# A change to a kernel

A Trainium2 kernel in raw Bass. Each change is traced through the code before it is run; then its result is given, and at the end why.

## The kernel

This version passes the check below. Parts that the changes do not touch are left out, as marked.

~~~python
from contextlib import ExitStack
import concourse.bass as bass
from concourse import mybir
F32 = mybir.dt.float32
BF16 = mybir.dt.bfloat16
I32 = mybir.dt.int32
ALU = mybir.AluOpType
ACT = mybir.ActivationFunctionType
AX_X = mybir.AxisListType.X
P = 128
T = 26
W = 112
R = 32
# ... lines 14 to 29 stand in the diff
    return CHUNKS[first][0], sum(CHUNKS[last])
def need(eng, sem, count):
    if not isinstance(count, int) or count > 0:
        eng.wait_ge(sem, count)
def opening(k):
    return isinstance(k, int) and k == 0
def repeat(eng, n, body):
# ... lines 37 to 40 left out
def phases(eng, iters, start, body):
    body(0, 0)
    for lo, hi, late in ((1, start, 0), (start, min(start + 1, iters), 1), (start + 1, iters, 2)):
        if lo < hi:
            with eng.Fori(lo, hi) as k:
                body(k, late)
class Marks:
    def __init__(self, sem, *names):
        self.sem, self.names = sem, names
    def of(self, ins):
        ins.then_inc(self.sem, 1)
# ... lines 52 to 63 stand in the diff
        for q in range(width):
            beside(k, late, q)
            for lag, stage in plan:
                if q >= lag:
                    stage(k, q - lag)
                elif not opening(k):
# ... lines 70 to 77 stand in the diff
                stage(iters - 1, width + q - lag)
def chunk(q):
    t0, nt = CHUNKS[q % NC_]
    return q // NC_, q % NC_, t0, nt
def gnn_kernel(nc, a, out):
    NPAD, C = a["x_rows"].shape
    N = a["nodes"]
    E = a["edges"]
    S = slabs_of(E)
    ITERS = S // U
    STEP = NODE_TILES * P
    STEPS = NPAD // STEP
    TILES = NPAD // P
    EPAD = S * T * P
    C1 = C + 1
    D = a["ea_nat"].shape[0]
    KW = a["w_hid0"].shape[0]
# ... lines 95 to 101 stand in the diff
    with ctx:
        def sb(name, shape, dt=F32, where=ctx):
            return where.enter_context(nc.sbuf_tensor(name, shape, dt))
        stage = [0]
        def pools(where, **banks):
            stage[0] += 1
            return {n: [where.enter_context(nc.psum_tensor(f"ps{stage[0]}_{n}{i}", [P, 512], F32)) for i in range(k)]
                    for n, k in banks.items()}
        class Sems(dict):
            def __init__(self, where, block):
                self.where, self.block = where, block
            def __missing__(self, n):
                self[n] = self.where.enter_context(nc.semaphore(f"{self.block}_{n}"))
                return self[n]
        sums = sb("sums", [C1, NPAD])
        rel = sb("rel", [P, S * T])
        head_i = sb("head_i", [1, HEADS], I32)
        base_i = sb("base_i", [1, S], I32)
        base_all = sb("base_all", [P, S])
        fits = sb("fits", [1, 1], I32)
        ident = sb("ident", [P, P])
        node_row = sb("node_row", [P, P])
        first = sb("first", [P, TILES])
# ... lines 125 to 129 left out
        w_hid1 = sb("w_hid1", [KE + 1, C + R], BF16)
        w_e0 = sb("w_e0", [C1, C])
# ... lines 132 to 152 left out
        q_rows = nc.dram_tensor("q_rows", (NPAD, C), F32, kind="Internal").ap()
        w_parts = nc.dram_tensor("w_parts", (4, EPAD), BF16, kind="Internal").ap()
        ea_parts = nc.dram_tensor("ea_parts", (3 * D + 1, EPAD), BF16, kind="Internal").ap()
        nf_rows = nc.dram_tensor("nf_rows", (NPAD, C), F32, kind="Internal").ap()
        w_hid0_rows = nc.dram_tensor("w_hid0_rows", (KW, C), BF16, kind="Internal").ap()
        near = nc.dram_tensor("near", (S, T * P), BF16, kind="Internal").ap()
        def chain(eng, sem):
            count = [0]
            def go(ins):
                count[0] += 1
                ins.then_inc(sem, 1)
                return count[0]
            def done():
                eng.wait_ge(sem, count[0])
# ... lines 167 to 174 left out
        with ExitStack() as st:
# ... lines 176 to 185 left out
            due = sb("due", [1, S], F32, st)
# ... lines 187 to 197 left out
            block = st.enter_context(nc.Block())
            @block.sync
            def _(sp):
# ... lines 201 to 212 left out
            def _(act):
                act.dma_start(w_parts[3:4, :], a["is_edge"]).then_inc(s["ones"], 16)
                act.dma_start(ea_parts[3 * D:3 * D + 1, :], a["is_edge"]).then_inc(s["ones"], 16)
                act.wait_ge(s["ones"], 32)
            @block.tensor
            def _(pe):
# ... lines 219 to 223 left out
            def _(v):
# ... lines 225 to 256 left out
                v.wait_ge(s["near"], 16)
# ... lines 258 to 262 left out
                v.tensor_copy(near_b[:], near_f[:]).then_inc(s["near"], 16)
# ... lines 264 to 276 left out
        def edge_pass(name, table, y=None, split_edges=False, stats=False, last=False):
            K = KE + 1 if last else KW
            HC = C + R if last else C
            M = C1 if last else C
            with ExitStack() as st:
# ... lines 282 to 288 stand in the diff
                part0 = [sb(f"{name}_part0_{i}", [P, CH * C1], BF16, st) for i in range(NC_)]
                part1 = [sb(f"{name}_part1_{i}", [P, CH * C1], BF16, st) for i in range(2)]
                part2 = [sb(f"{name}_part2_{i}", [P, CH * C1], BF16, st) for i in range(2)]
                hot = [sb(f"{name}_hot{i}", [P, CH * P], BF16, st) for i in range(2)]
# ... lines 293 to 299 stand in the diff
                    tot = sb("tot", [P, 2 * C], F32, st)
                    mom = sb("mom", [P, 2 * C], F32, st)
                    var = sb("var", [P, C], F32, st)
# ... lines 303 to 309 stand in the diff
                    xs = sb("xs", [P, NODE_TILES * C], F32, st)
                    xt = sb("xt", [C1, STEP], F32, st)
                    parts_y = sb("parts_y", [P, NODE_TILES * 6], F32, st)
                    mv_y = sb("mv_y", [P, NODE_TILES * 2], F32, st)
                    rstd = sb("rstd", [P, NODE_TILES], F32, st)
                    shift = sb("shift", [P, NODE_TILES], F32, st)
                    nf = sb("nf", [P, NODE_TILES * C], F32, st)
# ... lines 317 to 322 left out
                if split_edges:
# ... lines 324 to 331 left out
                    hid_p = [sb(f"hid_p{i}", [KE, C], BF16, st) for i in range(3)]
                    hid_t = sb("hid_t", [KE, C], F32, st)
                    tail_f = sb("tail_f", [KE + 1, R], F32, st)
                    hid_loads = [(hid_f[0], a["w_hid0"]), (hid_f[1], a["w_hid1"]), (pick[0], a["pick0"]),
                                 (pick[1], a["pick1"]), (tail_f, a["tail"])]
                ps = pools(st, hid=2, pre=2, win=2, **(dict(feat=1, node=1) if stats else dict(f=1, tot=1) if last else dict(node=1)))
                s = Sems(st, name)
# ... lines 339 to 370 stand in the diff
                    act.wait_ge(s["hid"], n + 1)
                    need(act, s["pre"], free)
                    act.activation(hid[b][0:C, 0:nt * P], ps["hid"][b][0:C, 0:nt * P], ACT.Relu).then_inc(s["rhid"], 1)
                def relu_features(act, q, b, n, free):
                    nt = CHUNKS[q % NC_][1]
                    act.wait_ge(s["f"], n + 1)
                    need(act, s["bn"], free)
                    act.activation(feat[b][:, 0:nt * P], ps["feat"][0][0:C, 0:nt * P], ACT.Relu).then_inc(s["rf"], 1)
                def tiles_of(x, nt, stride):
                    return x[:].rearrange("p (t c) -> p t c", c=stride)[:, 0:nt, 0:C]
                def relu_message(act, j, q, b, n, free, part_free):
                    t0, nt = CHUNKS[q % NC_]
                    m3 = got[j][:, t0 * C:(t0 + nt) * C].rearrange("p (t c) -> p t c", c=C)
                    act.wait_ge(s["add"], n + 1)
# ... lines 385 to 387 left out
                    act.activation(tiles_of(part0[q % NC_], nt, C1), m3, ACT.Relu).then_inc(s["part0"], 1)
                def subtract_first(v, q, b, n, free):
                    nt = CHUNKS[q % NC_][1]
                    v.wait_ge(s["part0"], n + 1)
# ... lines 392 to 394 left out
                def second_part(act, q, b, n, free):
# ... lines 396 to 398 left out
                    act.copy(tiles_of(part1[b], nt, C1), tiles_of(rem[b], nt, C)).then_inc(s["part1"], 1)
                def third_part(v, q, b, n, free):
                    nt = CHUNKS[q % NC_][1]
                    v.wait_ge(s["part1"], n + 1)
                    need(v, s["seg"], free)
                    v.tensor_tensor(tiles_of(part2[b], nt, C1), tiles_of(rem[b], nt, C), tiles_of(part1[b], nt, C1),
                                    ALU.subtract).then_inc(s["part2"], 1)
                def sum_window(pe, bank, hot_b, width, parts, t, start, stop):
                    for i, part in enumerate(parts):
                        mm = pe.matmul(bank[0:M, 0:width], part[:, t * C1:t * C1 + M], hot_b[:, t * width:(t + 1) * width],
                                       start=start and i == 0, stop=stop and i == 2)
                    return mm
# ... lines 411 to 415 left out
                def batch_statistics(v, slab, q, b, n):
# ... lines 417 to 421 left out
                    v.bn_stats(parts[:, c * 6:(c + 1) * 6], feat[b][:, 0:nt * P]).then_inc(s["bn"], 1)
                    if c == NC_ - 1:
# ... lines 424 to 426 left out
                        v.bn_aggr(mv1[:], parts[:]).then_inc(s["flush"], 1)
                        v.wait_ge(s["flush"], slab + 1)
                        v.tensor_copy(slab_mv[:, bass.ds(slab * 2, 2)], mv1[:]).then_inc(s["keep"], 1)
                def add_gathered(v, j, q, b, n, inc=True):
                    t0, nt = CHUNKS[q % NC_]
                    v.wait_ge(s["pre"], n + 1)
                    at = got[j][:, t0 * C:(t0 + nt) * C]
                    ins = v.tensor_tensor(at, at, ps["pre"][b][:, 0:nt * C], ALU.add)
                    return ins.then_inc(s["add"], 1) if inc else ins
                def add_squares(v, q, b, n):
# ... lines 437 to 439 left out
                    v.tensor_tensor(sumsq[:, 0:nt * C], sumsq[:, 0:nt * C], sq[b][:, 0:nt * C], ALU.add).then_inc(s["sumsq"], 1)
                def prepare(v):
# ... lines 442 to 451 left out
                        go(v.memset(none[:], -3e38))
                        go(v.memset(zeros[:], 0.0))
                        for x in acc:
                            go(v.memset(x[:], 0.0))
                        done()
# ... lines 457 to 464 stand in the diff
                        v.wait_ge(s["wf"], 16)
                        split(go, done, v, w_f[:], [x[:] for x in w_p])
                        go(v.memset(w_hid1[:], 0.0))
                        go(v.memset(sums[C:C1, :], 0.0))
                        v.wait_ge(s["hf"], 16 * len(hid_loads))
                        for x, m, to in ((hid_f[0], pick[0], w_hid0[:]), (hid_f[1], pick[1], w_hid1[0:KE, 0:C])):
                            K = x.shape[0]
# ... lines 472 to 483 left out
                    v.sem_inc(s["step"], 1)
# ... lines 485 to 504 left out
                def norm_nodes(v):
# ... lines 506 to 518 left out
                    v.wait_ge(s["root"], 1)
                    go(v.reciprocal(var[:], var[:]))
                    done()
                    go(v.tensor_tensor(node_g[:], var[:], gb_node[:, 0:C], ALU.mult))
                    done()
                    go(v.tensor_tensor(var[:], mom[:, 0:C], node_g[:], ALU.mult))
# ... lines 525 to 531 stand in the diff
                on_dve = Marks(s["n_dve"], *(("rows",) if split_edges else ("scaled", "added") if last else
                                             ("y", "stat0", "stat1", "aggr0", "aggr1", "recip", "shift", "x0", "x1",
                                              "nf0", "nf1", "acc0", "acc1")))
                def node_cols(i):
                    return bass.ds(i * STEP, STEP)
                def node_y(i):
                    return y[:, bass.ds(i * (NODE_TILES * C), NODE_TILES * C)]
# ... lines 539 to 541 left out
                def load_features(sp, i):
                    sp.wait_ge(s["step"], i + 1)
                    sp.nop(nofuse=True)
                    sp.dma_start(nf_in[:].rearrange("p (t c) -> p t c", c=C),
                                 nf_rows[node_cols(i), :].rearrange("(t p) c -> p t c", p=P)).then_inc(s["n_in"], 16)
                def first_layer(i):
                    nc.tensor.wait_ge(s["step"], i + 1)
# ... lines 549 to 553 left out
                def turn_cols(i):
                    on_act.wait(nc.tensor, "sums", i)
                    for t in range(NODE_TILES):
                        mm = nc.tensor.transpose(ps["node"][0][:, t * C:(t + 1) * C], cols[:, t * P:(t + 1) * P], ident[0:C, 0:C])
                    on_pe.of(mm)
                def second_rows(i):
                    on_act.wait(nc.tensor, "z", i)
                    for t in range(NODE_TILES):
                        mm = nc.tensor.matmul(ps["node"][0][:, t * C:(t + 1) * C], z[:, t * P:(t + 1) * P], w_conv[l][1][:],
                                              start=True, stop=True)
                    on_pe.of(mm)
                def turn_x2(i):
                    on_dve.wait(nc.tensor, "x1", i)
                    for t in range(NODE_TILES):
                        mm = nc.tensor.transpose(ps["node"][0][0:C, t * P:(t + 1) * P], xs[:, t * C:(t + 1) * C], ident[:])
                    on_pe.of(mm)
                def message_products(i):
                    on_act.wait(nc.tensor, "xt", i)
                    for t in range(NODE_TILES):
                        mm = nc.tensor.matmul(ps["node"][0][:, t * 2 * C:(t + 1) * 2 * C], xt[:, t * P:(t + 1) * P],
                                              w_wide[:, 0:2 * C], start=True, stop=True)
                    on_pe.of(mm)
                def node_products(i):
                    on_act.wait(nc.tensor, "pq", i)
                    for t in range(NODE_TILES):
                        mm = nc.tensor.matmul(ps["node"][0][:, t * C:(t + 1) * C], xt[:, t * P:(t + 1) * P],
                                              w_wide[:, 2 * C:3 * C], start=True, stop=True)
                    on_pe.of(mm)
                def relu_z(i):
                    on_pe.wait(nc.scalar, "a", i)
                    on_act.of(nc.scalar.activation(z[0:C, :], ps["node"][0][0:C, 0:STEP], ACT.Relu, bias=b_conv[l][0][:]))
                def clear_sums(i):
# ... lines 586 to 594 left out
                def root_y(i):
                    on_dve.wait(nc.scalar, "aggr1", i)
                    on_act.of(nc.scalar.activation(rstd[:], mv_y[:].rearrange("p (t m) -> p m t", m=2)[:, 1, :], ACT.Sqrt, bias=eps[:]))
                def copy_x2(i):
# ... lines 599 to 602 left out
                def store_pq(i):
# ... lines 604 to 610 left out
                def square_nf(i):
# ... lines 612 to 615 left out
                def copy_rows(i):
                    on_pe.wait(nc.vector, "turn", i)
                    on_dve.of(nc.vector.tensor_copy(rows_out[:], ps["node"][0][:, 0:NODE_TILES * C]))
                def residual(i):
# ... lines 620 to 631 left out
                def layer_norm(i):
# ... lines 633 to 642 left out
                def relu_nf(i):
# ... lines 644 to 648 left out
                def add_nf(i):
# ... lines 650 to 654 left out
                def end_step(i):
# ... lines 656 to 658 left out
                    v.sem_inc(s["step"], 1)
                def add_features(i):
                    v = nc.vector
                    v.wait_ge(s["n_in"], 16 * (i + 1))
                    at = nf_in[:].rearrange("p (t c) -> p t c", c=C)
                    on_dve.of(v.tensor_tensor(at, at, node_g[:].unsqueeze(1).to_broadcast([P, NODE_TILES, C]), ALU.mult))
                    on_dve.wait(v, "scaled", i)
                    on_dve.of(v.tensor_tensor(node_y(i), node_y(i), nf_in[:], ALU.add))
                    on_dve.wait(v, "added", i)
                    v.sem_inc(s["step"], 1)
                def node_stages(eng):
                    if last:
                        return [(3, add_features)] if eng is nc.vector else []
                    if split_edges:
                        return {nc.tensor: [(4, first_layer), (6, second_cols), (8, turn_cols)],
                                nc.scalar: [(5, relu_z), (7, relu_cols), (10, store_h1)],
                                nc.vector: [(9, copy_rows), (13, end_step)]}[eng]
                    return {nc.tensor: [(4, first_layer), (6, second_rows), (10, turn_x2), (12, message_products), (Q, node_products)],
                            nc.scalar: [(5, relu_z), (5, clear_sums), (8, root_y), (11, copy_x2), (13, store_pq), (Q + 2, square_nf)],
                            nc.vector: [(7, residual), (9, layer_norm), (Q + 1, relu_nf), (Q + 3, add_nf), (Q + 3, end_step)]}[eng]
                def node_steps(eng, lo, summed):
                    if eng is nc.sync:
                        if last:
                            if lo < STEPS:
                                with eng.Fori(lo, STEPS) as i:
                                    load_features(eng, i)
                        return
                    if eng is nc.gpsimd:
                        return
                    stages = node_stages(eng)
                    if eng is nc.tensor and not last:
                        for sem, count in summed:
                            eng.wait_ge(sem, count)
                        eng.nop(nofuse=True)
                    if stages and lo < STEPS:
                        with eng.Fori(lo, STEPS) as i:
# ... lines 695 to 720 stand in the diff
                        if split_edges:
                            load_piece(sp, k)
# ... lines 723 to 728 stand in the diff
                        if split_edges:
                            store_parts(sp, k)
                    phases(sp, ITERS, START, body)
                    if split_edges:
                        sp.wait_ge(s["init"], 1)
                        sp.dma_start(w_hid0_rows, w_hid0[:]).then_inc(s["whid"], 16)
                        sp.wait_ge(s["whid"], 16)
                        sp.wait_ge(s["eout"], 48 * ITERS)
                def load_piece(sp, k):
# ... lines 738 to 740 left out
                    sp.dma_start(e_f[:].rearrange("p (d i) -> p d i", d=D),
                                 a["ea_nat"][:, :, bass.ds(k * PIECE, PIECE)].rearrange("d p i -> p d i")).then_inc(s["ef"], 16)
# ... lines 743 to 761 left out
                def gpsimd_windows(gp):
                    def body(k):
                        for j in range(U):
                            for g, (_, end) in enumerate(GROUPS):
                                if not opening(k):
                                    gp.wait_ge(s["part0"], Q * (k - 1) + NC_ * j + end + 1)
                                if g == 0:
                                    gp.wait_ge(s[f"idx{j}"], 16 * (k + 1))
                                gp.nop(nofuse=True)
                                for t in range(*group_tiles(g)):
                                    gp.indirect_dma_start(got[j][:, t * C:(t + 1) * C], None, table,
                                                          bass.IndirectOffsetOnAxis(idx[j][:, t:t + 1], 0)
                                                          ).then_inc(s[f"got{j}{g}"], 16)
                    repeat(gp, ITERS, body)
# ... lines 776 to 788 stand in the diff
                        need(pe, s["add"], left(k, q))
# ... lines 790 to 813 stand in the diff
                    plan = [(0, lambda k, q: relu_hidden(act, q, q % 2, Q * k + q, left(k, q)))]
                    if stats:
                        plan += [(0, lambda k, q: relu_features(act, q, q % 2, Q * k + q, left(k, q)))]
                    def message(k, q):
                        part_free = Q * k + q - NC_ + 1
                        relu_message(act, chunk(q)[0], q, q % 2, Q * k + q, left(k, q), part_free)
# ... lines 820 to 824 left out
                def vector_windows(v):
                    def near_rows(k, q):
                        nt = chunk(q)[3]
                        v.wait_ge(s["hid"], Q * k + q + 1)
                        need(v, s["pre"], left(k, q))
                        v.tensor_scalar(hid[q % 2][C:C + R, 0:nt * P], ps["hid"][q % 2][C:C + R, 0:nt * P],
                                        0.0, None, ALU.is_equal).then_inc(s["hot_t"], 1)
                    def add_window(k, q):
                        j, c, _, _ = chunk(q)
# ... lines 834 to 843 stand in the diff
                        v.tensor_tensor(hot[q % 2][:, 0:nt * W].rearrange("p (t w) -> p t w", w=W),
                                        node_row[:, 0:W].unsqueeze(1).to_broadcast([P, nt, W]),
                                        rel[:, bass.ds((k * U + j) * T + t0, nt)].unsqueeze(2).to_broadcast([P, nt, W]),
                                        ALU.is_equal).then_inc(s["hot"], 1)
                    def add_rows(k, q):
                        j, c, _, _ = chunk(q)
                        for g, (start, _) in enumerate(GROUPS):
                            if c == start:
                                t0, t1 = group_tiles(g)
                                v.wait_ge(s[f"got{j}{g}"], 16 * (t1 - t0) * (k + 1))
                        add_gathered(v, j, q, q % 2, Q * k + q)
# ... lines 855 to 864 stand in the diff
                             (4, add_window), (2, one_hot)]
                    if stats:
                        plan += [(0, lambda k, q: batch_statistics(v, k * U + chunk(q)[0], q, q % 2, Q * k + q))]
                    plan += [(1, add_rows)]
                    if last:
                        plan += [(2, lambda k, q: add_squares(v, q, q % 2, Q * k + q))]
# ... lines 871 to 873 left out
                def sync_general(sp):
                    if split_edges:
# ... lines 876 to 883 left out
                        sp.wait_ge(s["eout"], 48 * ITERS)
                    def body(k):
                        if not opening(k):
                            sp.wait_ge(s["slab"], k)
# ... lines 888 to 891 left out
                def gpsimd_general(gp):
                    def body(k):
# ... lines 894 to 898 left out
                        for t in range(T):
                            gp.indirect_dma_start(got[0][:, t * C:(t + 1) * C], None, table,
                                                  bass.IndirectOffsetOnAxis(idx[0][:, t:t + 1], 0)).then_inc(s["got00"], 16)
                            if last:
                                gp.indirect_dma_start(got[1][:, t * C:(t + 1) * C], None, q_rows,
                                                      bass.IndirectOffsetOnAxis(q_idx[:, t:t + 1], 0)).then_inc(s["got10"], 16)
                    repeat(gp, S, body)
                def tensor_general(pe):
                    def body(k):
                        pe.wait_ge(s["row0"], ROWS * (k + 1))
                        if stats:
                            pe.wait_ge(s["srow0"], 48 * (k + 1))
                        for c, (t0, nt) in enumerate(CHUNKS):
# ... lines 912 to 917 left out
                            for t in range(nt):
                                mm = pe.matmul(ps["pre"][0][:, t * C:(t + 1) * C], hid[0][0:C if last else C1, t * P:(t + 1) * P],
                                               (w_e1 if last else w_e0)[:], start=True, stop=True)
                            mm.then_inc(s["pre"], 1)
                            pe.wait_ge(s["part2"], n + 1)
                            pe.nop(nofuse=True)
                            with pe.Fori(0, NW) as w:
                                pe.wait_ge(s["hot"], n * NW + w + 1)
                                for t in range(nt):
                                    mm = sum_window(pe, ps["win"][0], hot[0], P, (part0[c], part1[0], part2[0]), t,
                                                    t == 0, t == nt - 1)
                                mm.then_inc(s["win1"], 1)
# ... lines 930 to 943 left out
                def vector_general(v):
                    if split_edges:
                        repeat(v, ITERS, lambda k: split_piece(v, k))
                    def body(k):
                        need(v, s["slab"], k)
                        v.tensor_scalar(dst[:], rel[:, bass.ds(k * T, T)], base_all[:, bass.ds(k, 1)], None,
                                        ALU.add).then_inc(s["dst"], 1)
# ... lines 951 to 953 left out
                        for c, (t0, nt) in enumerate(CHUNKS):
                            n = k * NC_ + c
                            if last:
                                v.wait_ge(s["hid"], n + 1)
# ... lines 958 to 960 left out
                            if c == 0:
                                v.wait_ge(s["got00"], 16 * T * (k + 1))
                            if last:
                                if c == 0:
                                    v.wait_ge(s["got10"], 16 * T * (k + 1))
                                at = got[0][:, t0 * C:(t0 + nt) * C]
                                v.tensor_tensor(at, at, got[1][:, t0 * C:(t0 + nt) * C], ALU.add).then_inc(s["qadd"], 1)
                                v.wait_ge(s["qadd"], 2 * n + 1)
                                at3 = at.rearrange("p (t c) -> p t c", c=C)
                                v.tensor_tensor(at3, at3, c_all[:].unsqueeze(1).to_broadcast([P, nt, C]), ALU.add).then_inc(s["qadd"], 1)
# ... lines 971 to 974 left out
                            with v.Fori(0, NW) as w:
# ... lines 976 to 978 left out
                                v.tensor_tensor(hot[0][:, 0:nt * P].rearrange("p (t w) -> p t w", w=P),
                                                node_row[:].unsqueeze(1).to_broadcast([P, nt, P]),
                                                off[:, 0:nt].unsqueeze(2).to_broadcast([P, nt, P]),
                                                ALU.is_equal).then_inc(s["hot"], 1)
                                v.wait_ge(s["win1"], n * NW + w + 1)
                                at = sums[0:M, bass.ds(w * P, P)]
                                v.tensor_tensor(at, at, ps["win"][0][0:M, 0:P], ALU.add).then_inc(s["win0"], 1)
                                v.wait_ge(s["win0"], n * NW + w + 1)
                            if last:
                                add_squares(v, c, 0, n)
                        v.drain().then_inc(s["slab"], 1)
                    repeat(v, S, body)
                def both(eng, windows, general):
# ... lines 992 to 998 stand in the diff
                @block.sync
                def _(sp):
                    if split_edges:
                        sp.dma_start(w_f[:], a["w_nat"].rearrange("o p i -> (o p) i")).then_inc(s["wf"], 16)
                        for to, src in hid_loads:
                            sp.dma_start(to[:], src).then_inc(s["hf"], 16)
# ... lines 1005 to 1010 left out
                    if stats:
                        sp.wait_ge(s["step"], STEPS + 1)
                        sp.dma_start(p_rows[NPAD - 1:NPAD, :], none[:]).then_inc(s["pad"], 16)
                        sp.wait_ge(s["pad"], 16)
                @block.gpsimd
                def _(gp):
                    both(gp, gpsimd_windows, gpsimd_general)
                @block.tensor
                def _(pe):
# ... lines 1020 to 1031 left out
                def _(act):
# ... lines 1033 to 1044 left out
                def _(v):
                    prepare(v)
                    both(v, vector_windows, vector_general)
        def moments(v, ready, count, sem, k, y, parts, some, mv):
            n = UN * NODE_TILES
            v.wait_ge(ready, count)
            need(v, sem, (2 * n + 1) * k)
            for t in range(n):
                v.bn_stats(parts[:, t * 6:(t + 1) * 6], y[:, bass.ds((k * n + t) * C, C)]).then_inc(sem, 1)
            v.wait_ge(sem, (2 * n + 1) * k + n)
            v.nop(nofuse=True)
            for t in range(n):
                v.bn_aggr(some[:, 2 * t:2 * t + 2], parts[:, t * 6:(t + 1) * 6]).then_inc(sem, 1)
            v.wait_ge(sem, (2 * n + 1) * k + 2 * n)
            v.tensor_copy(mv[:, bass.ds(k * n * 2, n * 2)], some[:]).then_inc(sem, 1)
        def root(act, sem, mv, rstd):
            act.activation(rstd[:], mv[:].rearrange("p (t m) -> p m t", m=2)[:, 1, :], ACT.Sqrt, bias=eps[:]).then_inc(sem, 1)
        def scales(v, go, done, sem, mv, rstd, shift):
            v.wait_ge(sem, 1)
# ... lines 1064 to 1083 left out
        def finish(y, mv):
            with ExitStack() as st:
# ... lines 1086 to 1089 left out
                parts = sb("o_parts", [P, UN * NODE_TILES * 6], F32, st)
# ... lines 1091 to 1093 left out
                block = st.enter_context(nc.Block())
                n = UN * NODE_TILES
                iters = STEPS // UN
                @block.tensor
                def _(pe):
                    def add_up(k, q):
                        pe.wait_ge(s["sum"], UN * k + q + 1)
                        need(pe, s["y"], UN * k + q - 1)
                        for t in range(NODE_TILES):
                            mm = pe.matmul(ps["y"][q % 2][:, t * C:(t + 1) * C], part[q % 2][:, t * P:(t + 1) * P], w_fin[:],
                                           start=True, stop=True)
                        mm.then_inc(s["pe"], 1)
                    for i in range(CH):
                        mm = pe.matmul(ps["sq"][0][0:C, 0:1], sumsq[:, i * C:(i + 1) * C], ones[:, 0:1],
# ... lines 1108 to 1115 left out
                def _(act):
# ... lines 1117 to 1119 left out
                    def normalize(k):
                        for t in range(1, n, 2):
                            tile = k * n + t
                            at = y[:, bass.ds(tile * C, C)]
# ... lines 1124 to 1134 left out
                def _(v):
                    def add_products(k, q):
                        v.wait_ge(s["pe"], UN * k + q + 1)
                        at = y[:, bass.ds((k * UN + q) * NODE_TILES * C, NODE_TILES * C)]
# ... lines 1139 to 1141 left out
                    def normalize(k):
                        for t in range(0, n, 2):
                            tile = k * n + t
                            at = y[:, bass.ds(tile * C, C)]
                            v.tensor_scalar(at, at, rstd[:, bass.ds(tile, 1)], shift[:, bass.ds(tile, 1)],
                                            ALU.mult, ALU.add).then_inc(s["n0"], 1)
# ... lines 1148 to 1171 left out
                def _(sp):
                    def store(k):
# ... lines 1174 to 1176 left out
                        sp.dma_start(out[bass.ds(k * n * P, n * P), :].rearrange("(t p) c -> p t c", p=P),
                                     y[:, bass.ds(k * n * C, n * C)].rearrange("p (t c) -> p t c", c=C)).then_inc(s["out"], 16)
                    repeat(sp, iters, store)
                    sp.wait_ge(s["out"], 16 * iters)
# ... lines 1181 to 1185 left out
def kernel(x, src, dst, edge_attr_4, edge_weight1, **w):
# ... lines 1187 to 1189 left out
    N, C = x.shape
    E = src.shape[0]
    S = slabs_of(E)
    EPAD = S * T * P
    NPAD = -(-N // (UN * NODE_TILES * P)) * UN * NODE_TILES * P
# ... lines 1195 to 1198 left out
    def row(v):
        return np.asarray(v).reshape(1, -1)
    def col(v):
        return np.asarray(v).reshape(-1, 1)
    def parts_of(W, b):
        return np.tile(np.concatenate([W, W, W, b]), (3, 1))
    D = edge_attr_4.shape[1]
    rows = padded(x, NPAD, 0)
# ... lines 1207 to 1214 stand in the diff
    W_msg = np.asarray(w["L1_gnn_W_msg"])
    zero = np.zeros((1, C), f32)
    arrays = {
        "x_rows": rows,
        "x_tiles": rows.reshape(-1, P, C).transpose(1, 0, 2).reshape(P, -1),
        "x_cols": rows.T,
# ... lines 1221 to 1230 left out
        "node_row": np.tile(np.arange(P, dtype=f32), (P, 1)),
        "is_node": (np.arange(NPAD) < N).astype(f32).reshape(-1, P).T,
        "first": np.tile(np.arange(0, NPAD, P, dtype=f32), (P, 1)),
# ... lines 1234 to 1258 left out
~~~

## The check

Each version is built for the chip and then run in the instruction-level simulator with its race detector on. The run must end, and the outputs must be finite and agree with the reference within bounds. A version can fail by a data race, a semaphore race, a deadlock, NaN or inf, wrong values, a read of memory that it has not written, or a refusal by the build. The simulator fills memory that was never written with NaN and refuses most reads of bytes that still belong to an earlier tile. The race detector takes semaphore waits and drains, with what follows from them, as order. Queue order serves between TensorE's matmuls and transposes, except in the row-tile case below; on another engine it does not order a compute instruction's write after an earlier compute instruction's read, whatever the distance. It also counts as data races, when nothing orders them, two engines on one PSUM bank and 32-partition quadrant, reads included; two matmuls from different row tiles of one tiling mode into one bank and quadrant; and two Pool instructions in which different Q7 cores both read or both write the same 16 partitions, the cores being counted from each operand's start partition. A wait on an engine's compute instruction covers its earlier compute instructions. Most reads of SBUF or PSUM bytes last written under another tensor's name are refused, padding included.

## Change 1, to the kernel above

~~~diff
--- before.py
+++ after.py
@@ -14,16 +14,19 @@
 CH = 4
 CHUNKS = [(t, min(CH, T - t)) for t in range(0, T, CH)]
 NC_ = len(CHUNKS)
-U = 2
+U = 4
+HALF = 2
 Q = U * NC_
+QH = HALF * NC_
 NODE_TILES = 2
 UN = 10
 EPS = 1e-5
 def slabs_of(edges):
     return -(-edges // (T * P * U)) * U
 def inner_steps(n, npad, slabs):
-    iters, step = slabs // U, NODE_TILES * P
-    return max(min((n * (iters - 1) // iters - P) // step, npad // step, iters - 1), 0)
+    halves, step = slabs // HALF, NODE_TILES * P
+    steps = min((n * (halves - 1) // halves - P) // step, npad // step, halves - 1)
+    return max(steps // (U // HALF) * (U // HALF), 0)
 GROUPS = [(0, (NC_ + 1) // 2 - 1), ((NC_ + 1) // 2, NC_ - 1)]
 def group_tiles(g):
     first, last = GROUPS[g]
@@ -52,12 +55,15 @@
     def wait(self, eng, name, i):
         eng.wait_ge(self.sem, len(self.names) * i + self.names.index(name) + 1)
 def staged(eng, iters, width, plan, ahead=None, start=None, side=()):
+    parts = U // HALF
+    half = width // parts
     def beside(k, late, q):
+        h, at = q // half, q % half
         for place, stage in side:
-            if late > 0 and place == q:
-                stage(k - start)
-            if late > 1 and place == q + width:
-                stage(k - start - 1)
+            if late > 0 and place == at:
+                stage((k - start) * parts + h)
+            if (late > 1 or (late and h)) and place == at + half:
+                stage((k - start) * parts + h - 1)
     def body(k, late):
         if ahead:
             ahead(k)
@@ -70,8 +76,8 @@
                     stage(k - 1, q - lag + width)
     phases(eng, iters, iters if start is None else start, body)
     for place, stage in side:
-        if place >= width and start < iters:
-            stage(iters - 1 - start)
+        if place >= half and start < iters:
+            stage((iters - start) * parts - 1)
     for q in range(max(lag for lag, _ in plan)):
         for lag, stage in plan:
             if q < lag:
@@ -95,7 +101,8 @@
     KE = a["w_hid1"].shape[0]
     HEADS = S * NC_
     COLS = EPAD // P
-    FIRST = ITERS - inner_steps(N, NPAD, S)
+    PAIRS = U // HALF
+    FIRST = ITERS - inner_steps(N, NPAD, S) // PAIRS
     PIECE = COLS // ITERS
     assert STEPS % UN == 0 and COLS % ITERS == 0 and S <= P and N < NPAD and C + R <= P
     ctx = ExitStack()
@@ -282,7 +289,7 @@
                 idx = [sb(f"{name}_idx{j}", [P, T], I32, st) for j in range(U)]
                 got = [sb(f"{name}_got{j}", [P, T * C], F32, st) for j in range(U)]
                 AT = 64 if stats else 0
-                row = [sb(f"{name}_row{j}", [AT + K, T * P], BF16, st) for j in range(U)]
+                row = [sb(f"{name}_row{r}", [AT + K, T * P], BF16, st) for r in range(HALF)]
                 hid = [sb(f"{name}_hid{i}", [P, CH * P], F32, st) for i in range(2)]
                 msg = [sb(f"{name}_msg{i}", [P, CH * C], F32, st) for i in range(2)]
                 rem = [sb(f"{name}_rem{i}", [P, CH * C], F32, st) for i in range(2)]
@@ -293,7 +300,7 @@
                 dst = sb(f"{name}_dst", [P, T], F32, st)
                 off = sb(f"{name}_off", [P, CH], F32, st)
                 if last:
-                    w_q = [sb(f"{name}_w_q{j}", [P, NC_ * C], F32, st) for j in range(U)]
+                    w_q = [sb(f"{name}_w_q{r}", [P, NC_ * C], F32, st) for r in range(HALF)]
                     sq = [sb(f"{name}_sq{i}", [P, CH * C], F32, st) for i in range(2)]
                     spread = sb("spread", [C, P], F32, st)
                     slab_sq = sb("slab_sq", [C, S], F32, st)
@@ -303,7 +310,7 @@
                     nf_in = sb("nf_in", [P, NODE_TILES * C], F32, st)
                     q_idx = sb(f"{name}_q_idx", [P, T], I32, st)
                 if stats:
-                    srow = [row[j][0:KE, :] for j in range(U)]
+                    srow = [row[r][0:KE, :] for r in range(HALF)]
                     feat = [sb(f"{name}_feat{i}", [C, CH * P], F32, st) for i in range(2)]
                     parts = sb(f"{name}_parts", [C, NC_ * 6], F32, st)
                     mv1 = sb(f"{name}_mv1", [C, 2], F32, st)
@@ -339,32 +346,34 @@
                 block = st.enter_context(nc.Block())
                 def left(k, q):
                     return Q * k + q - 1
-                def load_rows(sp, j, slab):
+                def turn(k, j):
+                    return PAIRS * k + j // HALF
+                def load_rows(sp, r, slab):
                     src, n = (ea_parts, 3 * D + 1) if last else (w_parts, 4)
                     at = bass.ds(slab * (T * P), T * P)
                     for i in range(3):
-                        sp.dma_start(row[j][AT + i * n:AT + (i + 1) * n, :], src[:, at]).then_inc(s[f"row{j}"], 16)
+                        sp.dma_start(row[r][AT + i * n:AT + (i + 1) * n, :], src[:, at]).then_inc(s[f"row{r}"], 16)
                     if last:
-                        sp.dma_start(row[j][KE:KE + 1, :], near[bass.ds(slab, 1), :]).then_inc(s[f"row{j}"], 16)
+                        sp.dma_start(row[r][KE:KE + 1, :], near[bass.ds(slab, 1), :]).then_inc(s[f"row{r}"], 16)
                     if stats:
                         for i in range(3):
                             n = 3 * D + 1
-                            sp.dma_start(srow[j][i * n:(i + 1) * n, :], ea_parts[:, at]).then_inc(s[f"srow{j}"], 16)
+                            sp.dma_start(srow[r][i * n:(i + 1) * n, :], ea_parts[:, at]).then_inc(s[f"srow{r}"], 16)
                 ROWS = 16 * (4 if last else 3)
                 def load_idx(sp, j, slab):
                     sp.dma_start(idx[j][:], a["src_t"][bass.ds(slab, 1)].rearrange("s p t -> (s p) t")).then_inc(s[f"idx{j}"], 16)
                 w_hid = w_hid1 if last else w_hid0_at if stats else w_hid0
-                def hidden(pe, j, q, b, n, free):
+                def hidden(pe, r, q, b, n, free):
                     t0, nt = CHUNKS[q % NC_]
                     need(pe, s["rhid"], free)
                     if last:
                         need(pe, s["hot_t"], free)
-                    pe.matmul(ps["hid"][b][0:HC, 0:nt * P], w_hid[:], row[j][AT:AT + K, t0 * P:(t0 + nt) * P],
+                    pe.matmul(ps["hid"][b][0:HC, 0:nt * P], w_hid[:], row[r][AT:AT + K, t0 * P:(t0 + nt) * P],
                               start=True, stop=True).then_inc(s["hid"], 1)
-                def features(pe, j, q, b, n, free):
+                def features(pe, r, q, b, n, free):
                     t0, nt = CHUNKS[q % NC_]
                     need(pe, s["rf"], n)
-                    pe.matmul(ps["feat"][0][0:C, 0:nt * P], w_hid1[0:KE, 0:C], srow[j][:, t0 * P:(t0 + nt) * P],
+                    pe.matmul(ps["feat"][0][0:C, 0:nt * P], w_hid1[0:KE, 0:C], srow[r][:, t0 * P:(t0 + nt) * P],
                               start=True, stop=True).then_inc(s["f"], 1)
                 def relu_hidden(act, q, b, n, free):
                     nt = CHUNKS[q % NC_][1]
@@ -457,8 +466,8 @@
                     if last:
                         fold_edges(v)
                         norm_nodes(v)
-                        for j in range(U):
-                            v.tensor_copy(w_q[j][0:C, :].rearrange("p (k c) -> p k c", c=C),
+                        for r in range(HALF):
+                            v.tensor_copy(w_q[r][0:C, :].rearrange("p (k c) -> p k c", c=C),
                                           w_e1[:].unsqueeze(1).to_broadcast([C, NC_, C]))
                     if split_edges:
                         go, done = chain(v, s["wcut"])
@@ -525,7 +534,7 @@
                     done()
                     go(v.tensor_tensor(node_b[:], gb_node[:, C:2 * C], var[:], ALU.subtract))
                     done()
-                START = max(1, ITERS - STEPS) if last else FIRST
+                START = max(1, ITERS - STEPS // PAIRS) if last else FIRST
                 l = 1 if stats else 0
                 on_pe = Marks(s["n_pe"], *(("a", "b", "turn") if split_edges else ("a", "b", "turn", "pq", "nf")))
                 on_act = Marks(s["n_act"], *(("z", "cols", "sums") if split_edges else ("z", "clear", "root", "y", "xt", "pq", "sq")))
@@ -695,26 +704,29 @@
                             for _, stage in stages:
                                 stage(i)
                 def sync_windows(sp):
-                    def free(sem, k, j, c):
-                        if not opening(k):
-                            sp.wait_ge(s[sem], Q * (k - 1) + NC_ * j + c + 1)
+                    def free(sem, k, j):
+                        if not opening(k) or j >= HALF:
+                            sp.wait_ge(s[sem], Q * k + NC_ * (j - HALF + 1))
                             sp.nop(nofuse=True)
                     def slab_idx(k, j):
-                        free("add", k, j, GROUPS[-1][0])
+                        if not opening(k):
+                            for g in range(len(GROUPS)):
+                                t0, t1 = group_tiles(g)
+                                sp.wait_ge(s[f"got{j}{g}"], 16 * (t1 - t0) * k)
+                                sp.nop(nofuse=True)
                         load_idx(sp, j, k * U + j)
                     def slab_rows(k, j):
-                        free("hid", k, j, NC_ - 1)
+                        r = j % HALF
+                        free("hid", k, j)
                         if stats:
-                            free("f", k, j, NC_ - 1)
-                        load_rows(sp, j, k * U + j)
+                            free("f", k, j)
+                        load_rows(sp, r, k * U + j)
                         if last:
-                            free("pre", k, j, NC_ - 1)
+                            free("pre", k, j)
                             for c in range(NC_):
                                 h = sp.value_load(head_i[0:1, bass.ds((k * U + j) * NC_ + c, 1)], min_val=0, max_val=N - R)
-                                sp.dma_start(w_q[j][C:C + R, c * C:(c + 1) * C], q_rows[bass.ds(h, R), :]).then_inc(s[f"q{j}"], 16)
+                                sp.dma_start(w_q[r][C:C + R, c * C:(c + 1) * C], q_rows[bass.ds(h, R), :]).then_inc(s[f"q{r}"], 16)
                     def body(k, late):
-                        if late and last:
-                            load_features(sp, k - START)
                         if opening(k):
                             for j in range(U):
                                 slab_idx(k, j)
@@ -723,6 +735,8 @@
                             if opening(k):
                                 sp.wait_ge(s["wout"], 48)
                         for j in range(U):
+                            if late and last and j % HALF == 0:
+                                load_features(sp, (k - START) * PAIRS + j // HALF)
                             if not opening(k):
                                 slab_idx(k, j)
                             slab_rows(k, j)
@@ -776,13 +790,14 @@
                 def tensor_windows(pe):
                     def hidden_rows(k, q):
                         j, c, _, _ = chunk(q)
+                        r = j % HALF
                         if c == 0:
-                            pe.wait_ge(s[f"row{j}"], ROWS * (k + 1))
-                        hidden(pe, j, q, q % 2, Q * k + q, left(k, q))
+                            pe.wait_ge(s[f"row{r}"], ROWS * (turn(k, j) + 1))
+                        hidden(pe, r, q, q % 2, Q * k + q, left(k, q))
                         if stats:
                             if c == 0:
-                                pe.wait_ge(s[f"srow{j}"], 48 * (k + 1))
-                            features(pe, j, q, q % 2, Q * k + q, left(k, q))
+                                pe.wait_ge(s[f"srow{r}"], 48 * (turn(k, j) + 1))
+                            features(pe, r, q, q % 2, Q * k + q, left(k, q))
                     def pre(k, q):
                         j, c, t0, nt = chunk(q)
                         pe.wait_ge(s["rhid"], Q * k + q + 1)
@@ -790,24 +805,25 @@
                         if last:
                             pe.wait_ge(s["hot_t"], Q * k + q + 1)
                             if c == 0:
-                                pe.wait_ge(s[f"qc{j}"], k + 1)
+                                pe.wait_ge(s[f"qc{j % HALF}"], turn(k, j) + 1)
                         for t in range(nt):
                             mm = pe.matmul(ps["pre"][q % 2][:, t * C:(t + 1) * C], hid[q % 2][0:P if last else C1, t * P:(t + 1) * P],
-                                           w_q[j][:, c * C:(c + 1) * C] if last else w_e0[:], start=True, stop=True)
+                                           w_q[j % HALF][:, c * C:(c + 1) * C] if last else w_e0[:], start=True, stop=True)
                         mm.then_inc(s["pre"], 1)
                     def segment(k, q):
                         j, c, t0, nt = chunk(q)
+                        r = j % HALF
                         if c == 0:
-                            need(pe, s[f"win{j}"], k)
+                            need(pe, s[f"win{r}"], turn(k, j))
                         pe.wait_ge(s["part2"], Q * k + q + 1)
                         pe.wait_ge(s["hot"], Q * k + q + 1)
                         for t in range(nt):
-                            mm = sum_window(pe, ps["win"][j], hot[q % 2], W, (part0[q % NC_], part1[q % 2], part2[q % 2]), t,
+                            mm = sum_window(pe, ps["win"][r], hot[q % 2], W, (part0[q % NC_], part1[q % 2], part2[q % 2]), t,
                                             t0 + t == 0, t0 + t == T - 1)
                         mm.then_inc(s["seg"], 1)
                     def summed(i):
-                        for j in range(U):
-                            pe.wait_ge(s[f"win{j}"], i + START)
+                        for r in range(HALF):
+                            pe.wait_ge(s[f"win{r}"], i + START * PAIRS)
                     staged(pe, ITERS, Q, [(0, hidden_rows), (1, pre), (3, segment)],
                            start=START, side=([] if last else [(4, summed)]) + node_stages(pe))
                 def scalar_windows(act):
@@ -834,10 +850,11 @@
                         if c < NC_ - 1:
                             return
                         b = v.value_load(base_i[0:1, bass.ds(k * U + j, 1)], min_val=0, max_val=N - W)
+                        r = j % HALF
                         v.wait_ge(s["seg"], Q * k + q + 1)
-                        need(v, s[f"win{1 - j}"], k + j)
+                        need(v, s[f"win{1 - r}"], turn(k, j) + r)
                         at = sums[0:M, bass.ds(b, W)]
-                        v.tensor_tensor(at, at, ps["win"][j][0:M, 0:W], ALU.add).then_inc(s[f"win{j}"], 1)
+                        v.tensor_tensor(at, at, ps["win"][r][0:M, 0:W], ALU.add).then_inc(s[f"win{r}"], 1)
                     def one_hot(k, q):
                         j, _, t0, nt = chunk(q)
                         need(v, s["seg"], left(k, q))
@@ -855,10 +872,11 @@
                     def add_constants(k, q):
                         j, c, _, _ = chunk(q)
                         if c == 0:
-                            v.wait_ge(s[f"q{j}"], 16 * NC_ * (k + 1))
-                            at = w_q[j][C:C + R, :].rearrange("p (k c) -> p k c", c=C)
+                            r = j % HALF
+                            v.wait_ge(s[f"q{r}"], 16 * NC_ * (turn(k, j) + 1))
+                            at = w_q[r][C:C + R, :].rearrange("p (k c) -> p k c", c=C)
                             v.tensor_tensor(at, at, c_all[C:C + R, :].unsqueeze(1).to_broadcast([R, NC_, C]),
-                                            ALU.add).then_inc(s[f"qc{j}"], 1)
+                                            ALU.add).then_inc(s[f"qc{r}"], 1)
                     plan = [(0, near_rows), (0, add_constants)] if last else []
                     plan += [(2, lambda k, q: subtract_first(v, q, q % 2, Q * k + q, left(k, q))),
                              (3, lambda k, q: third_part(v, q, q % 2, Q * k + q, left(k, q))),
@@ -992,7 +1010,7 @@
                     flag = eng.value_load(fits[:], min_val=0, max_val=1)
                     with eng.If(flag == 1):
                         windows(eng)
-                        node_steps(eng, ITERS - START, [(s[f"win{j}"], ITERS) for j in range(U)])
+                        node_steps(eng, (ITERS - START) * PAIRS, [(s[f"win{r}"], ITERS * PAIRS) for r in range(HALF)])
                     with eng.Else():
                         general(eng)
                         node_steps(eng, 0, [(s["slab"], S)])
@@ -1207,8 +1225,8 @@
     src_p = padded(src, EPAD, NPAD - 1).reshape(S, T, P)
     dst_p = padded(dst, EPAD, -1).reshape(S, T, P)
     heads = dst_p[:, ::CH, 0]
-    first_iter = S // U - inner_steps(N, NPAD, S)
-    due = ((np.arange(S) // U - first_iter + 1) * NODE_TILES * P).astype(f32).reshape(1, -1)
+    first_half = S // HALF - inner_steps(N, NPAD, S)
+    due = ((np.arange(S) // HALF - first_half + 1) * NODE_TILES * P).astype(f32).reshape(1, -1)
     tail = np.zeros((3 * (3 * D + 1) + 1, R), f32)
     tail[3 * D] = -np.arange(R)
     tail[-1] = 1
~~~

### Trace

1. Hunks in order.
- Constants: U 2→4, HALF=2, QH=14 added, Q 14→28. `inner_steps` counts halves and rounds down to an even number.
- `staged`: side stages run per half; tail condition `place >= half`.
- In FIRST, `inner_steps` is divided by PAIRS=2.
- row, w_q, srow: two slots indexed by r. idx and got grow to four.
- `load_rows`, `hidden`, `features`: r in place of j; `turn(k, j)`.
- `prepare`: w_q loop over HALF.
- START for the last pass.
- `sync_windows`: new `free`; idx freed by got counts; `load_features` per half.
- `tensor_windows`: row, srow, qc and win counts by turn; ps win[r].
- `summed`, `add_window`, `add_constants`, `node_steps` counts.
- Host: `due` per half.

2. Constants. T=26 and CH=4 give NC_=7. GROUPS is [(0,3),(4,6)], so its groups hold 16 and 10 tiles. Q=28 is even, so q % 2 keeps alternating across k, and q % 7 still indexes part0. PIECE becomes T*U=104, twice the old 52. The two extra got buffers add 2*26*C*4 bytes per partition; C and several buffers are not printed, so no space total can be formed.

3. Can a row slot be overwritten early? `free` waits for `Q * k + NC_ * (j - HALF + 1)`. For k=0, j=2 that is 7: the seven hid matmuls of slab 0, the previous user of row[0]. For k=0, j=3 it is 14. For k=1, j=0 it is 28-7=21, slabs 0 to 2 done; slot 0's last user was slab 2. For k=1, j=1 it is 28, slab 3 done. The same counts serve f and pre. On the read side `ROWS * (turn(k, j) + 1)` gives one load for j=0, two for j=2, three at k=1, j=0. Loads into one slot are separated by that wait on consumed matmuls, so the row sems cannot mix increments. This closes.

4. Are idx slots freed properly? `sp.wait_ge(s[f"got{j}{g}"], 16 * (t1 - t0) * k)` covers all 26 gathers of the k-1 trip in both groups, the full count. They have then finished reading idx[j]. That is sound.

5. Window banks. `need(v, s[f"win{1 - r}"], turn(k, j) + r)`: j=0 needs win1 at 2k, j=1 needs win0 at 2k+1, j=2 needs win1 at 2k+1, j=3 needs win0 at 2k+2. Each is exactly the preceding slab's add, so overlapping windows of sums are ordered. `segment` with c==0 needs win{r} at turn, the preceding add out of that same bank. A PE write therefore follows the DVE read there, as the Trainium skill's rule of guarding PSUM by bank and quadrant asks.

6. `summed(i)` at place 4: for h=0 at k=START it asks for 2*START on both win sems. The last slab of START-1 is added on DVE at its q=3, with seg from PE q=2, before PE q=4. For h=1, q=18, it asks for 2*START+1; slab 1 ends at q=13 and is added on DVE at q=17, with seg from PE q=16. No cycle.

7. Side places. `beside` has half=28//2=14, `h, at = q // 14, q % 14`. It fires a stage when `place == at` (0..13) or `place == at + half` (14..27). Which places do the lists hold? The split pass has 4, 6, 8 / 5, 7, 10 / 9, 13; the last pass has 3. All are within 0..13, so those passes fire each stage once per half. For example, split-pass `end_step(0)` fires at DVE q=13, before `first_layer(1)` at PE q=18.

8. The stats pass has `(Q, node_products)`, `(Q + 2, square_nf)`, `(Q + 1, relu_nf), (Q + 3, add_nf), (Q + 3, end_step)`. The diff does not touch these lines, and QH appears nowhere beyond its definition and nowhere in the printed code of `node_stages`. With Q=28 the places are 28, 30, 29, 31, 31. Can any q match? The largest value of at + half is 13+14=27. So none of these five stages runs inside `staged`'s body. Before the change Q=14 was `width`, and `place == q + width` matched 14..17.

9. Does the tail make it good? `if place >= half and start < iters: stage((iters - start) * parts - 1)` runs each once, after the whole `phases` loop, for the last index only. The intermediate indices get none.

10. What depends on them in the loop? `first_layer(i)` begins `nc.tensor.wait_ge(s["step"], i + 1)`. Printed increments of step are `v.sem_inc(s["step"], 1)` in `prepare`, giving 1, then in `end_step` and `add_features`. In the stats pass `add_features` is not in the list, and `end_step` is at place 31.
Run the first late trip, k=START=FIRST, h=0: PE q=4 calls `first_layer(0)`, needs step >= 1, and passes.
At q=18, h=1, `place == at` with at=4 calls `first_layer(1)`, which needs step >= 2. The value is 1.

11. Could DVE still reach its tail and run `end_step`? PE is stopped at the start of q=18, before its plan for that q, so pre for chunk 17 and hid for chunk 18 of this trip are never issued. DVE's `add_rows` at its q=18 has lag 1 and waits `s["pre"]` for chunk 17. It stops too, far from its tail; ACT stops on `s["hid"]`. The cycle is PE on step, DVE on pre. Neither ends.

12. Is the side path entered? It needs `inner_steps` > 0. The result is rounded to an even number, so any non-zero value is at least 2, and then FIRST is at most ITERS-1 and both halves of a trip run. Zero would arise only with N*(halves-1)//halves - 128 under 512, or fewer than three halves. N and E are not printed, but the overlap machinery exists for larger graphs, and npad//step is at least 10. The fits flag must also select the windows branch; its computation is left out. In the general branch `node_steps(eng, 0, ...)` runs every stage in order and would not stop.

13. Remaining places. `add_constants` and qc count by turn, as in step 3. `load_features` at j=0 and j=2 waits for step >= i+1, supplied in the last pass by `add_features` at DVE q=3 and q=17; rows of slab 2 are first needed at PE q=14, so nothing cycles there. `node_steps` starts at `(ITERS - START) * PAIRS`, matching the side indices. The host's `due` counts halves consistently with `first_half`.

14. Weighing. The split pass traces clean in the printed lines. In the stats pass the places written with Q fall outside the half-based scheme, so `end_step` goes missing and `first_layer(1)` waits for ever on any schedule that takes the side path. A space refusal from the larger got and edge pieces is a lesser possibility. The forecast is a deadlock.

Verdict before the run: it deadlocks (chance of passing: 4 in 100).

### Result

The version deadlocked.

~~~text
DeadlockException: Deadlock detected!
simulate(): machine quiescent with 15 timeline(s) still parked — deadlock:
  Core 0: PE waits for DVE, DVE waits for ACT, ACT waits for PE.
  The program has branches, so an instruction said to be still to come may never run.
  Core 0: PE is stuck at I-12207 (Matmult, kernel.py:558): conv1_step (Sem181) is 1 and must be >= 2. DVE I-18698 (EventSemaphore, just before kernel.py:402) would add 1, but comes 457 instructions after I-17652, where DVE is stuck; 2 more instructions would add to it.
  Core 0: DVE is stuck at I-17652 (BNStats, kernel.py:431): conv1_rf (Sem186) is 242 and must be >= 243. ACT I-14796 (Activation, kernel.py:387) adds 1 on each pass of its loop, and ACT is stuck in that loop at I-15059; 69 more instructions would add to it.
  Core 0: ACT is stuck at I-15059 (EventSemaphore, just before kernel.py:382): conv1_hid (Sem168) is 242 and must be >= 243. PE I-11776 (Matmult, kernel.py:371) adds 1 on each pass of its loop, and PE is stuck in that loop a
~~~

## Trying a fix

Steps 8 to 11 found it: places from Q lie beyond `at + half`. PE needs `conv1_step` at 2 and it is 1. DVE waits for `conv1_rf` 243 (not `pre`, as step 11 said), and ACT for `conv1_hid` 243; both are 242. The message ends cut.

~~~diff
--- before.py
+++ after.py
@@ -683,7 +683,7 @@
                                 nc.scalar: [(5, relu_z), (7, relu_cols), (10, store_h1)],
                                 nc.vector: [(9, copy_rows), (13, end_step)]}[eng]
-                    return {nc.tensor: [(4, first_layer), (6, second_rows), (10, turn_x2), (12, message_products), (Q, node_products)],
-                            nc.scalar: [(5, relu_z), (5, clear_sums), (8, root_y), (11, copy_x2), (13, store_pq), (Q + 2, square_nf)],
-                            nc.vector: [(7, residual), (9, layer_norm), (Q + 1, relu_nf), (Q + 3, add_nf), (Q + 3, end_step)]}[eng]
+                    return {nc.tensor: [(4, first_layer), (6, second_rows), (10, turn_x2), (12, message_products), (QH, node_products)],
+                            nc.scalar: [(5, relu_z), (5, clear_sums), (8, root_y), (11, copy_x2), (13, store_pq), (QH + 2, square_nf)],
+                            nc.vector: [(7, residual), (9, layer_norm), (QH + 1, relu_nf), (QH + 3, add_nf), (QH + 3, end_step)]}[eng]
                 def node_steps(eng, lo, summed):
                     if eng is nc.sync:
~~~

With QH=14 the five places become 14 to 17, so `beside` runs them in the next half. `end_step(0)` comes at DVE q=17, ahead of `first_layer(1)` at PE q=18, and each engine keeps its order of marks. The tail supplies the last index alone. No space is added, and the build already passed. The rest of this pass and the last pass have not yet run; their printed counts by turn trace clean, so a hidden second fault is the smaller risk. Chance of passing: 88 in 100.

The patched version stopped with an error in the simulator.

~~~text
RuntimeError: Attempt to wait on semaphore #109 finish_f_in but uncleared and last updated by setup_dve
~~~

### A second try, on top of the first

The first fault is gone: the passes now end, and one that it hid shows. `finish_f_in` is given semaphore 109, which `setup_dve` last updated and nobody cleared. `Sems` takes a new semaphore at each new name. With U at 4, `for j in range(U)` makes `idx2`, `idx3`, `got20`, `got21`, `got30` and `got31` new in each pass; the rows, windows and `w_q` kept two names. In three passes that is 18 more, so `finish` likely wraps round to numbers of the setup; how numbers are handed out is not printed. A repair can give those 18 back. Sharing by `j % HALF` does so for both families. Since loads of two slabs in flight may not fill one slab's count, each slab's loads must then wait for the earlier slab's on their semaphore.

~~~diff
--- before.py
+++ after.py
@@ -362,5 +362,5 @@
                 ROWS = 16 * (4 if last else 3)
                 def load_idx(sp, j, slab):
-                    sp.dma_start(idx[j][:], a["src_t"][bass.ds(slab, 1)].rearrange("s p t -> (s p) t")).then_inc(s[f"idx{j}"], 16)
+                    sp.dma_start(idx[j][:], a["src_t"][bass.ds(slab, 1)].rearrange("s p t -> (s p) t")).then_inc(s[f"idx{j % HALF}"], 16)
                 w_hid = w_hid1 if last else w_hid0_at if stats else w_hid0
                 def hidden(pe, r, q, b, n, free):
@@ -713,6 +713,8 @@
                             for g in range(len(GROUPS)):
                                 t0, t1 = group_tiles(g)
-                                sp.wait_ge(s[f"got{j}{g}"], 16 * (t1 - t0) * k)
+                                sp.wait_ge(s[f"got{j % HALF}{g}"], 16 * (t1 - t0) * (turn(k, j) - 1))
                                 sp.nop(nofuse=True)
+                        need(sp, s[f"idx{j % HALF}"], 16 * turn(k, j))
+                        sp.nop(nofuse=True)
                         load_idx(sp, j, k * U + j)
                     def slab_rows(k, j):
@@ -781,10 +783,12 @@
                                     gp.wait_ge(s["part0"], Q * (k - 1) + NC_ * j + end + 1)
                                 if g == 0:
-                                    gp.wait_ge(s[f"idx{j}"], 16 * (k + 1))
+                                    gp.wait_ge(s[f"idx{j % HALF}"], 16 * (turn(k, j) + 1))
+                                t0, t1 = group_tiles(g)
+                                need(gp, s[f"got{j % HALF}{g}"], 16 * (t1 - t0) * turn(k, j))
                                 gp.nop(nofuse=True)
                                 for t in range(*group_tiles(g)):
                                     gp.indirect_dma_start(got[j][:, t * C:(t + 1) * C], None, table,
                                                           bass.IndirectOffsetOnAxis(idx[j][:, t:t + 1], 0)
-                                                          ).then_inc(s[f"got{j}{g}"], 16)
+                                                          ).then_inc(s[f"got{j % HALF}{g}"], 16)
                     repeat(gp, ITERS, body)
                 def tensor_windows(pe):
@@ -868,5 +872,5 @@
                             if c == start:
                                 t0, t1 = group_tiles(g)
-                                v.wait_ge(s[f"got{j}{g}"], 16 * (t1 - t0) * (k + 1))
+                                v.wait_ge(s[f"got{j % HALF}{g}"], 16 * (t1 - t0) * (turn(k, j) + 1))
                         add_gathered(v, j, q, q % 2, Q * k + q)
                     def add_constants(k, q):
~~~

Each pass asks for as many semaphores as before the change, so `finish` should get its old numbers. Slabs j and j + 2 share a count by `turn`; the new waits order each later increment behind the counted ones. They wait only for loads already issued, so no cycle arises. SP asks for `turn(k, j) - 1`, the gathers of the last trip. The risks are the guess about numbering, wrong values in a stage not yet compared, and register pressure from the added waits. Chance of passing: 84 in 100.

The patched version passed the check.

The run confirms that both patches together pass; the patched version was not run on a chip. That `finish` wraps round to the setup's numbers was a guess at left-out lines, and so were the three passes. The cure adds more order than needed: the gathers of slabs j and j + 2 in one group no longer overlap. `Sems` still clears nothing in its printed lines, so another count of names may bring the second fault back; clearing at its exit is the other place to mend.

## Why change 1 failed

The first rule comes from the code: a side stage runs inside the loop only if its place can equal `at` or `at + half`. Before the change the match was against `width`, which equalled `Q`, so places written with `Q` were reached in the next trip.

The second rule comes from the simulator: a semaphore number last updated under one name, here `setup_dve`, may not be waited on under another, here `finish_f_in`, while it is uncleared, because the wait would count from the old value. `Sems` creates one for each new name, and its printed lines never clear it. Before the change fewer names were taken, which likely kept `finish` clear of such a number.

A chip would hang on the first fault too, since the Trainium skill lists an unsatisfiable set of semaphore waits as a cause of hangs (not run).

The trace in hindsight. Steps 8 to 10 decided the first fault. Step 11 is false in "DVE's `add_rows` at its q=18 has lag 1 and waits `s["pre"]` for chunk 17. It stops too" and in "DVE on pre": `plan` puts `batch_statistics`, lag 0, ahead of `add_rows`, so DVE stops earlier, on rf for chunk 18, and the chain is PE on DVE, DVE on ACT, ACT on PE. The ACT half of that step holds.

The result settles step 12's doubts: the windows branch and its side path were taken. The space refusal held open in step 14 did not occur. No step counted the semaphores that four slots of idx and got take, so the second fault went unseen until the patched version of the first try ran.

To carry over. When a loop's period is split, so that a constant such as `Q` no longer equals the modulus that the scheduler matches against, check every place written with that constant: test each against the largest value the match can reach. Where the split adds slots, count the semaphores that their names take as well.
